# A change to a kernel

A Trainium2 kernel in raw Bass. Each change is traced through the code before it is run; then its result is given, and at the end why.

## The inputs

From the reference program:

~~~python
kernel_name = 'mk_adj_preln_d1_adj_512_981dc4'
_drawn_inputs = setup_inputs
def setup_inputs(seed: int = 0):
    np.random.seed(seed)
    _w = jnp.asarray
    def _rec_inputs():
        import jax
        import jax.numpy as jnp
        _gk = jax.random.key(seed)
        x = 7.22e-05 + 1 * jax.random.normal(jax.random.fold_in(_gk, 1), (16, 1024, 512), jnp.float32)
        _a = jax.random.bernoulli(jax.random.fold_in(_gk, 2), 0.00390625, (16, 1024, 1024))
        _a = jnp.logical_or(_a, jnp.swapaxes(_a, -1, -2))
        _a = jnp.logical_or(_a, jnp.eye(1024, dtype=bool))
        _af = _a.astype(jnp.float32)
        _af = _af * jax.random.uniform(jax.random.fold_in(_gk, 3), (16, 1024, 1024), jnp.float32, 0.05, 1)
        adj = _af
        return x, adj
    x, adj = _rec_inputs()
    def _L0_gnn_setup():
        import jax, jax.numpy as jnp
        import numpy as np
        B, N, D = (8, 2048, 512)
        key = jax.random.key(seed)
        ks = jax.random.split(key, 8)
        scale = 0.5 / np.sqrt(D)
        x = jax.random.normal(ks[0], (B, N, D), dtype=jnp.float32)
        adj = jax.random.uniform(ks[1], (B, N, N), dtype=jnp.float32)
        Wq_w = jax.random.normal(ks[2], (D, D), dtype=jnp.float32) * scale
        Wk_w = jax.random.normal(ks[3], (D, D), dtype=jnp.float32) * scale
        Wv_w = jax.random.normal(ks[4], (D, D), dtype=jnp.float32) * scale
        Wq_b = jnp.zeros((D,), dtype=jnp.float32)
        Wk_b = jnp.zeros((D,), dtype=jnp.float32)
        Wv_b = jnp.zeros((D,), dtype=jnp.float32)
        return {'x': x, 'adj': adj, 'Wq_w': Wq_w, 'Wq_b': Wq_b, 'Wk_w': Wk_w, 'Wk_b': Wk_b, 'Wv_w': Wv_w, 'Wv_b': Wv_b}
    _L0_gnn_all = _L0_gnn_setup()
    _L0_gnn_in = {k: v for k, v in _L0_gnn_all.items() if k in ('Wq_w', 'Wq_b', 'Wk_w', 'Wk_b', 'Wv_w', 'Wv_b', )}
    del _L0_gnn_all
    return {
        "x": x,
        "adj": adj,
        "L0_gnn_Wq_w": _L0_gnn_in["Wq_w"],
        "L0_gnn_Wq_b": _L0_gnn_in["Wq_b"],
        "L0_gnn_Wk_w": _L0_gnn_in["Wk_w"],
        "L0_gnn_Wk_b": _L0_gnn_in["Wk_b"],
        "L0_gnn_Wv_w": _L0_gnn_in["Wv_w"],
        "L0_gnn_Wv_b": _L0_gnn_in["Wv_b"],
    }
def setup_inputs(seed=0):
    import zlib
    import numpy as np
    out = dict(_drawn_inputs(seed))
    spreads = {'L0_gnn_Wq_b': (0.0, 0.1), 'L0_gnn_Wk_b': (0.0, 0.1), 'L0_gnn_Wv_b': (0.0, 0.1)}
    factors = {}
    for name, (base, spread) in spreads.items():
        noise = np.random.default_rng([zlib.crc32(name.encode()), seed]).standard_normal(out[name].shape)
        drawn = base * np.exp(spread * noise) if base else spread * noise
        out[name] = jnp.asarray(drawn.astype(out[name].dtype))
    for name, factor in factors.items():
        out[name] = (out[name] * factor).astype(out[name].dtype)
    return out
~~~

## The kernel

This version passes the check below. Parts that the changes do not touch are left out, as marked.

~~~python
from contextlib import ExitStack
import concourse.bass as bass
from concourse import mybir
def adjacency_attention_kernel(nc, x, adj, wq, bq, wk, bk, wv, bv, out):
    ALU = mybir.AluOpType
    ACT = mybir.ActivationFunctionType
    AX = mybir.AxisListType
    F32 = mybir.dt.float32
    F32R = mybir.dt.float32r
    P = 128
    EPS = 1e-5
    B, N, D = x.shape
    BANK = 512
    TILES = N // P
    CH = D // P
    HALVES = N // BANK
    TPH = TILES // HALVES
    GROUPS = CH * HALVES
    UNITS = HALVES * TILES
    SQ = 32
    QUADS = P // SQ
    RING = 4
    TOTALS = 5
    LAG = 3
    assert D == BANK and HALVES == 2 and TPH == CH == QUADS == 4 and B % 2 == 0
# ... lines 26 to 41 stand in the diff
    adj_blocks = adj.rearrange("b (Q a c m) (K g j) -> b K g Q c m a j", Q=HALVES, a=QUADS, m=TPH, K=HALVES, g=QUADS)
    with ExitStack() as ctx:
        def sb(name, shape, dt=F32):
            return ctx.enter_context(nc.sbuf_tensor(name, shape, dt))
        def sem(name):
            return ctx.enter_context(nc.semaphore(name))
        mT_hi = sb("mT_hi", [P, CH, D], F32R)
        mT_lo = sb("mT_lo", [P, CH, D], F32R)
        wvT_hi = sb("wvT_hi", [P, CH, D], F32R)
        wvT_lo = sb("wvT_lo", [P, CH, D], F32R)
        hT_hi = sb("hT_hi", [P, CH, N], F32R)
        hT_lo = sb("hT_lo", [P, CH, N], F32R)
        uT_hi = sb("uT_hi", [P, CH, N], F32R)
        uT_lo = sb("uT_lo", [P, CH, N], F32R)
        v_hi = sb("v_hi", [P, TILES, D], F32R)
        v_lo = sb("v_lo", [P, TILES, D], F32R)
        pT_hi = sb("pT_hi", [P, RING, BANK], F32R)
        pT_lo = sb("pT_lo", [P, RING, BANK], F32R)
        xn = sb("xn", [P, BLOCKS, P])
        res = sb("res", [P, TPH, D])
        adj_in = sb("adj_in", [P, HALVES, TILES * QUADS // 2, P])
        prob = sb("prob", [P, RING, BANK])
# ... lines 64 to 70 stand in the diff
        unused = sb("unused", [P, P])
        a_col = sb("a_col", [P, CH])
        bqk = sb("bqk", [P, 1])
# ... lines 74 to 76 left out
        bias_col = sb("bias_col", [P, 2 * CH])
# ... lines 78 to 84 stand in the diff
        var_eps = sb("var_eps", [P, BLOCKS])
        minus_half = sb("minus_half", [P, BLOCKS])
        rstd = sb("rstd", [P, BLOCKS])
        shift = sb("shift", [P, BLOCKS])
        s_block = sb("s_block", [P, BLOCKS])
        s_col = sb("s_col", [P, TILES])
        quad_sum = sb("quad_sum", [P, TILES * QUADS // 2])
        row_inv = sb("row_inv", [P, TILES])
        gathered = sb("gathered", [SQ, QUADS, BLOCKS])
        total = sb("total", [SQ, BLOCKS])
        wk_in = adj_in[:, 0].rearrange("p (c e) q -> p c (e q)", c=CH)
        wq_in = adj_in[:, 1].rearrange("p (c e) q -> p c (e q)", c=CH)
# ... lines 97 to 103 stand in the diff
        biases_loaded = sem("biases_loaded")
# ... lines 105 to 108 left out
        x_loaded = [sem("x_half0_loaded"), sem("x_half1_loaded")]
# ... lines 110 to 112 left out
        consts_ready = sem("consts_ready")
# ... lines 114 to 116 left out
        rstd_ready = sem("rstd_ready")
# ... lines 118 to 120 left out
        mT_done = sem("mT_done")
# ... lines 122 to 129 stand in the diff
        o_done = sem("o_done")
# ... lines 131 to 134 left out
        c_ready = sem("c_ready")
        a_ready = sem("a_ready")
        hT_hi_ready = sem("hT_hi_ready")
        uT_hi_ready = sem("uT_hi_ready")
        v_hi_ready = sem("v_hi_ready")
        exp_ready = sem("exp_ready")
        pT_hi_ready = sem("pT_hi_ready")
# ... lines 142 to 153 stand in the diff
        hT_lo_ready = sem("hT_lo_ready")
        uT_lo_ready = sem("uT_lo_ready")
        v_lo_ready = sem("v_lo_ready")
# ... lines 157 to 162 left out
        quads_gathered = sem("quads_gathered")
        total_ready = sem("total_ready")
        out_ready = sem("out_ready")
        def summed(b, u):
            half, i = divmod(u, TILES)
# ... lines 168 to 192 stand in the diff
            queue.dma_start(wq_in[:, c], wq[c * P:(c + 1) * P, :]).then_inc(wqk_loaded[c], 16)
        def load_wv(queue, c):
# ... lines 195 to 197 left out
        def _(sp):
# ... lines 199 to 225 left out
            def graph(b, following):
# ... lines 227 to 240 left out
                if following:
                    store_out(b, 1)
# ... lines 243 to 261 stand in the diff
            sp.wait_ge(bq_rows_ready, CH)
            sp.wait_ge(bk_rows_ready, CH)
            load_adj(0, 0)
            load_adj(0, 1)
            sp.wait_ge(wvT_done, CH)
            load_res(0, 0)
            with sp.Fori(0, B - 1) as b:
                graph(b, True)
# ... lines 270 to 282 stand in the diff
                    for i in range(TILES):
# ... lines 284 to 293 left out
                        if 2 <= i < 2 + TPH:
                            m = i - 2
                            if m == 0:
                                pool.wait_ge(res_loaded, 16 * HALVES * b + 16 * (half + 1))
# ... lines 298 to 323 stand in the diff
                    pool.wait_ge(wq_bk_ready, c - 1)
                pool.tensor_tensor(wq_bk, wq_bk, wq_rows[c], ALU.add).then_inc(wq_bk_ready, 1)
            def add_bq_row(c):
                pool.wait_ge(bq_rows_ready, c + 1)
                if c > 1:
# ... lines 329 to 341 stand in the diff
            with pool.Fori(0, B - 1) as b:
                graph(b, True)
            graph(B - 1, False)
        @block.scalar
        def _(act):
            def hidden_hi(b, g):
                act.wait_ge(xnT_ready, GROUPS * b + g + 1)
                half, c = divmod(g, CH)
                act.activation(hT_hi[:, c, half * BANK:(half + 1) * BANK], xnT(b, g), ACT.Relu
                               ).then_inc(hT_hi_ready, 1)
            def normalised_relu(blocks, done):
                for n in blocks:
                    act.activation(xn[:, n], xn[:, n], ACT.Relu, bias=shift[:, n:n + 1], scale=rstd[:, n:n + 1]
# ... lines 355 to 365 stand in the diff
            def scaled_wq(c):
# ... lines 367 to 372 left out
            def scaled_wk(c):
                act.wait_ge(wqk_loaded[c], 32)
                act.activation(wk_rows[c], wk_in[:, c], ACT.Copy, scale=bq_col[:, c:c + 1]
                               ).then_inc(bq_rows_ready, 1)
            def weights_hi(e):
                act.wait_ge(mT_done, 1)
                act.activation(mT_hi[:, e].rearrange("q (e p) -> q e p", e=CH),
                               o_ps[:, e].rearrange("q (p e) -> q e p", e=CH), ACT.Copy).then_inc(mT_hi_ready, 1)
            def key_bias_row():
                act.wait_ge(c_done, 1)
                for g in range(QUADS):
                    rows = slice(g * SQ, (g + 1) * SQ)
                    act.activation(c_block[rows, :], o_ps[rows, 0, g * P:(g + 1) * P], ACT.Copy
                                   ).then_inc(c_ready, 1)
            def query_bias():
                act.wait_ge(a_done, 1)
                act.activation(a_col[:, :], o_ps[:, 1, 0:CH], ACT.Copy).then_inc(a_ready, 1)
                act.activation(bqk[:, :], o_ps[:, 1, CH:CH + 1], ACT.Copy).then_inc(a_ready, 1)
                act.wait_ge(a_ready, 2)
            def weight_hi(e):
# ... lines 393 to 403 stand in the diff
                    act.activation(uT_hi[:, c, half * BANK:(half + 1) * BANK], work[:, U_BANK[g]], ACT.Identity,
                                   bias=a_col[:, c:c + 1]).then_inc(uT_hi_ready, 1)
                act.wait_ge(s_ready, b + 1)
# ... lines 407 to 424 left out
                        hidden_hi(b + 1, g)
# ... lines 426 to 471 stand in the diff
            graph(B - 1, False)
# ... lines 473 to 476 left out
        def _(dve):
            def row_stats(blocks):
                for n in blocks:
                    dve.bn_stats(stats[:, n], xn[:, n]).then_inc(stats_done, 1)
            def reduce_gathered(no, count):
                dve.wait_ge(quads_gathered, QUADS * no + QUADS)
                dve.reduce_sum(total[:, 0:count], gathered[:, :, 0:count].rearrange("p g n -> p n g"), axis=AX.X
                               ).then_inc(total_ready, 1)
                dve.wait_ge(total_ready, no + 1)
            def quadrant_total(no, parts, count):
                for g in range(QUADS):
# ... lines 488 to 553 stand in the diff
                    dve.scalar_tensor_tensor(out=unused[:, :], in0=xn[:, n], scalar=0.0, in1=c_block[:, :],
                                             op0=ALU.max, op1=ALU.mult, accum_out=s_block[:, n:n + 1]
# ... lines 556 to 567 stand in the diff
                if g >= 1:
                    dve.wait_ge(hT_lo_ready, GROUPS * b + (g if g < CH else g - RING + 1))
# ... lines 570 to 575 left out
            def hidden_lo(b, g):
                dve.wait_ge(hT_hi_ready, GROUPS * b + g + 1)
                half, c = divmod(g, CH)
                cols = slice(half * BANK, (half + 1) * BANK)
# ... lines 580 to 599 stand in the diff
                for g in groups:
# ... lines 601 to 621 left out
            def reciprocals(b, half, no):
                dve.wait_ge(quad_sum_ready, HALVES * b + half + 1)
                quadrant_total(no, quad_sum, TPH * QUADS)
                sums = total[:, 0:TPH * QUADS].rearrange("p (m a) -> p m a", a=QUADS)
                for a in range(QUADS):
                    rows = slice(a * SQ, (a + 1) * SQ)
                    last = dve.reciprocal(row_inv[rows, half * TPH:(half + 1) * TPH], sums[:, :, a])
                last.then_inc(row_inv_ready, 1)
# ... lines 630 to 640 left out
            def values_lo(b, i):
                dve.wait_ge(v_hi_ready, TILES * b + i + 1)
# ... lines 643 to 653 stand in the diff
                    dve.wait_ge(uT_hi_ready, GROUPS * b + g + 1)
                    half, c = divmod(g, CH)
                    cols = slice(half * BANK, (half + 1) * BANK)
                    dve.scalar_tensor_tensor(out=uT_lo[:, c, cols], in0=work[:, U_BANK[g]],
                                             scalar=a_col[:, c:c + 1], in1=uT_hi[:, c, cols].bitcast(F32),
                                             op0=ALU.add, op1=ALU.subtract).then_inc(uT_lo_ready, 1)
# ... lines 660 to 666 stand in the diff
                            dve.wait_ge(x_loaded[part // 2], 16 * QUADS * b + 2 * 16 * QUADS)
                        row_stats(range(part * TILES, (part + 1) * TILES))
                for u in range(UNITS):
# ... lines 670 to 678 left out
                    dve.tensor_tensor(pT_lo[:, u % RING], prob[:, u % RING], pT_hi[:, u % RING].bitcast(F32),
                                      ALU.subtract).then_inc(pT_lo_ready, 1)
                    if following:
# ... lines 682 to 696 stand in the diff
                    dve.wait_ge(hT_lo_ready, GROUPS * (b + 1) + CH)
# ... lines 698 to 704 stand in the diff
                dve.tensor_tensor(mT_lo[:, e].rearrange("q (e p) -> q e p", e=CH),
                                  o_ps[:, e].rearrange("q (p e) -> q e p", e=CH),
                                  mT_hi[:, e].rearrange("q (e p) -> q e p", e=CH).bitcast(F32), ALU.subtract
                                  ).then_inc(mT_lo_ready, 1)
            def wvT_low(e):
# ... lines 710 to 760 stand in the diff
                graph(b, True)
            graph(B - 1, False)
        @block.tensor
        def _(pe):
            def product(out_ps, lhs_hi, lhs_lo, rhs_hi, rhs_lo, first, last):
# ... lines 766 to 781 stand in the diff
# ... lines 782 to 792 left out
            def weighted_sum(b, u):
                half, i = divmod(u, TILES)
                pe.wait_ge(pT_lo_ready, UNITS * b + u + 1)
                for m in range(TPH):
                    if half and i == 0:
                        pe.wait_ge(out_ready, TILES * b + m + 1)
                    last = product(o_ps[:, m], pT_hi[:, u % RING, m * P:(m + 1) * P],
                                   pT_lo[:, u % RING, m * P:(m + 1) * P],
# ... lines 801 to 829 stand in the diff
                    if g < 4:
                        pe.wait_ge(v_lo_ready, TILES * b + TILES - 3 + g)
# ... lines 832 to 846 left out
            def key_bias_row():
                pe.wait_ge(mT_lo_ready, 1)
                pe.wait_ge(wk_bq_ready, CH - 1)
                pe.matmul(o_ps[:, 0], ones[:, :], wk_bq, start=True, stop=True).then_inc(c_done, 1)
# ... lines 851 to 861 left out
            def weight_product(c, outs=range(CH)):
                pe.wait_ge(wqk_loaded[c], 32)
                for e in outs:
                    last = pe.matmul(o_ps[:, e], by_feature(wk_in, c)[:, e], wq_in[:, c],
                                     start=(c == 0), stop=(c == CH - 1))
                if c == CH - 1 and outs.stop == CH:
                    last.then_inc(mT_done, 1)
            def transpose_wv(e):
                for c in range(CH):
# ... lines 871 to 900 stand in the diff
                graph(b, True)
# ... lines 902 to 919 left out
~~~

## The check

Each version is built for the chip and then run in the instruction-level simulator with its race detector on. The run must end, and the outputs must be finite and agree with the reference within bounds. A version can fail by a data race, a semaphore race, a deadlock, NaN or inf, wrong values, a read of memory that it has not written, or a refusal by the build. The simulator fills memory that was never written with NaN and refuses most reads of bytes that still belong to an earlier tile.

## Change 1, to the kernel above

~~~diff
--- before.py
+++ after.py
@@ -26,16 +26,14 @@
     BLOCKS = TILES * QUADS
     FIRST_PART, SECOND_PART = slice(0, BANK // 2), slice(BANK // 2, BANK)
     BPH = BLOCKS // HALVES
-    FIRST_EACH = QUADS // 2
     WARM_UP = 7
     FIRST_NORMALISED, NORMALISED_EACH = 8, 4
     U_BANK = [(3, 0, 1, 2)[g % 4] for g in range(GROUPS)]
     V_BANK = U_BANK
-    MEAN_AT, VAR_AT = 64, 128
-    WV_BANK = (0, 1, 3, 0)
-    SUM_BANK_0 = 2
+    WV_BANK = (0, 1, 2, 0)
     BIAS_BANK = 3
-    EARLY = 4
+    FIRST_V_BANK = [(3, 0)[i % 2] for i in range(TILES)]
+    XT_BANK = (3, 1, 2, 1, 2, 1, 2, 1)
     x_blocks = x.rearrange("b (M a c m) (g j) -> b M g c m a j", M=HALVES, a=QUADS, m=TPH, g=QUADS)
     x_rows = x.rearrange("b (M p m) d -> b p M (m d)", p=P, m=TPH)
     out_rows = out.rearrange("b (M p m) d -> b p M (m d)", p=P, m=TPH)
@@ -64,7 +62,6 @@
         e_sb = sb("e_sb", [P, 2, BANK])
         prob_sum = sb("prob_sum", [P, BANK])
         ident = sb("ident", [P, P])
-        fold = sb("fold", [P, P])
         c_block = sb("c_block", [P, P])
         bv_rep = sb("bv_rep", [P, D])
         spare = sb("spare", [P, BANK])
@@ -78,7 +75,7 @@
         bq_col, bk_col = bias_col[:, 0:CH], bias_col[:, CH:2 * CH]
         stats = sb("stats", [P, BLOCKS, 2, 3])
         means, squares = stats[:, :, :, 1], stats[:, :, :, 2]
-        block_sum = sb("block_sum", [P, BLOCKS])
+        row_sum = sb("row_sum", [P, TILES])
         minus_mean = sb("minus_mean", [P, BLOCKS])
         dev = sb("dev", [P, BLOCKS, 2])
         dev_sq = sb("dev_sq", [P, BLOCKS, 2])
@@ -97,7 +94,7 @@
         wv_in = res
         wk_bq, wq_bk = e_sb[:, 0], e_sb[:, 1]
         wk_rows = (wk_bq, prob[:, 2], prob[:, 3], spare[:, :])
-        wq_rows = (wq_bk, prob_sum[:, :], prob[:, 2], prob[:, 3])
+        wq_rows = (wq_bk, prob_sum[:, :], prob[:, 0], prob[:, 1])
         work = ctx.enter_context(nc.psum_tensor("work", [P, 4, BANK], F32))
         o_ps = ctx.enter_context(nc.psum_tensor("o_ps", [P, TPH, BANK], F32))
         wqk_loaded = [sem(f"wqk{c}_loaded") for c in range(CH)]
@@ -122,8 +119,6 @@
         c_done = sem("c_done")
         a_done = sem("a_done")
         wvT_done = sem("wvT_done")
-        mean_done = sem("mean_done")
-        var_done = sem("var_done")
         uT_done = sem("uT_done")
         v_done = sem("v_done")
         scores_done = sem("scores_done")
@@ -142,12 +137,11 @@
         bq_bk_ready = sem("bq_bk_ready")
         wvT_lo_ready = sem("wvT_lo_ready")
         stats_done = sem("stats_done")
-        mean_sum_ready = sem("mean_sum_ready")
+        first_stats_done = sem("first_stats_done")
         var_step_done = sem("var_step_done")
-        var_sum_ready = sem("var_sum_ready")
         var_ready = sem("var_ready")
         xn_ready = sem("xn_ready")
-        first_xn_by_scalar = sem("first_xn_by_scalar")
+        first_xn_ready = sem("first_xn_ready")
         xnT_ready = sem("xnT_ready")
         s_block_ready = sem("s_block_ready")
         s_ready = sem("s_ready")
@@ -168,25 +162,24 @@
             return (TILES - 1) * (HALVES * b + half) + max(i, 1)
         def norm_no(b, half=None):
             return b + HALVES if half is None else half + 1
-        def norm_blocks(half=None):
-            return slice(0, BLOCKS) if half is None else slice(half * BPH, (half + 1) * BPH)
+        def first_tiles(half):
+            return slice(half * TPH, (half + 1) * TPH)
+        def total_no(b, k):
+            return TOTALS * b + k - 1
         def xn_normalised(b, blocks):
-            return BLOCKS * b + blocks - TILES * FIRST_EACH
-        def first_by_vector(i):
-            return range(QUADS * i, QUADS * i + FIRST_EACH)
-        def first_by_scalar(i):
-            return range(QUADS * i + FIRST_EACH, QUADS * (i + 1))
+            return BLOCKS * (b - 1) + blocks
+        def first_row(i):
+            half, m = divmod(i, TPH)
+            return xn[:, half * BPH:(half + 1) * BPH].rearrange("p (m e) j -> p m (e j)", m=TPH)[:, m]
         def tile_cols(i):
             return slice(i * P, (i + 1) * P)
         def xnT(b, g):
             return spare[:, :] if g < CH else prob[:, g % RING]
-        def first_xnT(i):
-            return prob[:, i % 2]
         block = ctx.enter_context(nc.Block())
-        def load_first_x(queue, half, g):
-            queue.dma_start(xn[g * SQ:(g + 1) * SQ, half * BPH:(half + 1) * BPH]
-                            .rearrange("c (m a) j -> c m a j", m=TPH),
-                            x_blocks[0, half, g]).then_inc(x_loaded[half], 16)
+        def load_first_x(queue, i):
+            half, m = divmod(i, TPH)
+            queue.dma_start(first_row(i), x_rows[0, :, half].rearrange("p (m d) -> p m d", d=D)[:, m]
+                            ).then_inc(x_loaded[half], 16)
         def load_wk(queue, c):
             queue.dma_start(wk_in[:, c], wk[c * P:(c + 1) * P, :]).then_inc(wqk_loaded[c], 16)
         def load_wq(queue, c):
@@ -243,19 +236,19 @@
                     load_res(b + 1, 0)
                 else:
                     store_last_tiles()
-            load_wk(sp, 0)
-            load_wq(sp, 0)
-            for g in range(2):
-                load_first_x(sp, 0, g)
-            load_wk(sp, 1)
-            load_wq(sp, 1)
+            for c in range(2):
+                load_wk(sp, c)
+                load_wq(sp, c)
+            for i in range(TPH):
+                load_first_x(sp, i)
+            load_wk(sp, 2)
+            load_wq(sp, 2)
             load_wv(sp, 0)
             load_wv(sp, 2)
-            for c in range(2, CH):
-                load_wk(sp, c)
-                load_wq(sp, c)
-            for g in range(QUADS):
-                load_first_x(sp, 1, g)
+            load_wk(sp, 3)
+            load_wq(sp, 3)
+            for i in range(TPH, TILES):
+                load_first_x(sp, i)
             sp.dma_start(bv_rep[:, :], bv.rearrange("(a d) -> a d", a=1).partition_broadcast(P)
                          ).then_inc(bv_loaded, 16)
             sp.wait_ge(mT_done, 1)
@@ -270,13 +263,13 @@
             graph(B - 1, False)
         @block.gpsimd
         def _(pool):
-            def reciprocal_std(b, half=None):
-                pool.wait_ge(var_ready, norm_no(b, half))
-                cols = norm_blocks(half)
+            def reciprocal_std(no, cols):
+                pool.wait_ge(var_ready, no)
                 pool.tensor_tensor(rstd[:, cols], var_eps[:, cols], minus_half[:, cols], ALU.pow
                                    ).then_inc(rstd_ready, 1)
-            def shifts(blocks):
-                pool.tensor_tensor(shift[:, blocks], minus_mean[:, blocks], rstd[:, blocks], ALU.mult
+            def shifts(no, cols):
+                pool.wait_ge(rstd_ready, no)
+                pool.tensor_tensor(shift[:, cols], minus_mean[:, cols], rstd[:, cols], ALU.mult
                                    ).then_inc(shift_ready, 1)
             def graph(b, following):
                 for half in range(HALVES):
@@ -298,26 +291,17 @@
                             pool.tensor_tensor(res[:, m], res[:, m], bv_rep[:, :], ALU.add
                                                ).then_inc(res_bv_ready, 1)
                         if following and u == TILES - 2:
-                            reciprocal_std(b + 1)
-                            pool.wait_ge(rstd_ready, norm_no(b + 1))
-                            shifts(norm_blocks())
+                            reciprocal_std(norm_no(b + 1), slice(0, BLOCKS))
+                            shifts(norm_no(b + 1), slice(0, BLOCKS))
             pool.memset(ones[:, :], 1.0).then_inc(consts_ready, 1)
             pool.memset(ident[:, :], 0.0).then_inc(consts_ready, 1)
             pool.memset(minus_half[:, :], -0.5).then_inc(consts_ready, 1)
-            pool.memset(fold[:, :], 0.0).then_inc(consts_ready, 1)
-            pool.wait_ge(consts_ready, 4)
+            pool.wait_ge(consts_ready, 3)
             pool.affine_select(out=ident[:, :], in_=ident[:, :], compare_op=ALU.not_equal, fill=1.0,
                                base=0, pattern=[[-1, P]], channel_multiplier=1).then_inc(consts_ready, 1)
-            fold_blocks = fold[:, :].rearrange("p (a r) -> p a r", r=SQ)
-            for a in range(QUADS):
-                pool.affine_select(out=fold_blocks, in_=fold_blocks, compare_op=ALU.not_equal, fill=1.0,
-                                   base=-a * SQ, pattern=[[0, QUADS], [-1, SQ]], channel_multiplier=1
-                                   ).then_inc(consts_ready, 1)
-                pool.wait_ge(consts_ready, 6 + a)
             def first_normalisation(half):
-                reciprocal_std(0, half)
-                pool.wait_ge(rstd_ready, half + 1)
-                shifts(norm_blocks(half))
+                reciprocal_std(half + 1, first_tiles(half))
+                shifts(half + 1, first_tiles(half))
             def add_bk_row(c):
                 pool.wait_ge(bk_rows_ready, c + 1)
                 if c > 1:
@@ -329,13 +313,11 @@
                     pool.wait_ge(wk_bq_ready, c - 1)
                 pool.tensor_tensor(wk_bq, wk_bq, wk_rows[c], ALU.add).then_inc(wk_bq_ready, 1)
             add_bq_row(1)
+            first_normalisation(0)
             add_bk_row(1)
-            first_normalisation(0)
-            pool.wait_ge(hT_lo_ready, 2)
+            first_normalisation(1)
             add_bq_row(2)
             add_bq_row(3)
-            first_normalisation(1)
-            pool.wait_ge(hT_lo_ready, TILES)
             add_bk_row(2)
             add_bk_row(3)
             pool.wait_ge(bv_loaded, 16)
@@ -355,11 +337,15 @@
                                    ).then_inc(done, 1)
             def first_normalised(i):
                 act.wait_ge(shift_ready, i // TPH + 1)
-                normalised_relu(first_by_scalar(i), first_xn_by_scalar)
+                act.activation(first_row(i), first_row(i), ACT.Relu, bias=shift[:, i:i + 1], scale=rstd[:, i:i + 1]
+                               ).then_inc(first_xn_ready, 1)
             def first_hidden_hi(i):
                 act.wait_ge(xnT_ready, i + 1)
-                act.activation(hT_hi[:, :, tile_cols(i)], first_xnT(i).rearrange("p (c r) -> p c r", c=CH), ACT.Relu
-                               ).then_inc(hT_hi_ready, 1)
+                act.activation(hT_hi[:, :, tile_cols(i)], work[:, XT_BANK[i]].rearrange("p (c r) -> p c r", c=CH),
+                               ACT.Copy).then_inc(hT_hi_ready, 1)
+            def first_values_hi(i):
+                act.wait_ge(v_done, i + 1)
+                act.activation(v_hi[:, i], work[:, FIRST_V_BANK[i]], ACT.Copy).then_inc(v_hi_ready, 1)
             def values_hi(b, i):
                 act.wait_ge(v_done, TILES * b + i + 1)
                 act.activation(v_hi[:, i], work[:, V_BANK[i]], ACT.Copy).then_inc(v_hi_ready, 1)
@@ -393,11 +379,8 @@
                 act.wait_ge(wvT_done, e + 1)
                 act.activation(wvT_hi[:, e], work[:, WV_BANK[e]], ACT.Copy).then_inc(wvT_hi_ready, 1)
             def graph(b, following, first=False):
-                for i in range(TILES):
-                    if not first or i >= EARLY:
-                        values_hi(b, i)
-                if first:
-                    query_bias()
+                for i in range(0 if first else TILES):
+                    values_hi(b, i)
                 for g in range(GROUPS):
                     act.wait_ge(uT_done, GROUPS * b + g + 1)
                     half, c = divmod(g, CH)
@@ -426,46 +409,44 @@
             for n, bias in enumerate((bq, bk)):
                 act.dma_start(bias_rows[n * CH:(n + 1) * CH, :], bias.rearrange("(c p) -> c p", p=P)
                               ).then_inc(biases_loaded, 16)
-            for g in range(2, QUADS):
-                load_first_x(act, 0, g)
             act.wait_ge(biasT_done, 1)
             act.activation(bias_col[:, :], work[:, BIAS_BANK, 0:2 * CH], ACT.Copy).then_inc(biasT_ready, 1)
             act.wait_ge(biasT_ready, 1)
             for c in range(2):
                 scaled_wk(c)
                 scaled_wq(c)
-            for e in range(3):
-                weight_hi(e)
+            weight_hi(0)
             first_normalised(0)
+            weight_hi(1)
+            first_normalised(1)
+            weight_hi(2)
+            first_hidden_hi(0)
             weight_hi(3)
-            first_normalised(1)
-            first_hidden_hi(0)
-            scaled_wk(2)
-            scaled_wk(3)
             first_normalised(2)
             first_hidden_hi(1)
             first_normalised(3)
+            first_hidden_hi(2)
+            scaled_wk(2)
+            scaled_wk(3)
+            first_hidden_hi(3)
+            weights_hi(0)
+            first_normalised(4)
             scaled_wq(2)
-            first_hidden_hi(2)
-            weights_hi(0)
-            first_hidden_hi(3)
+            first_normalised(5)
             scaled_wq(3)
-            values_hi(0, 0)
-            weights_hi(1)
-            first_normalised(4)
-            first_normalised(5)
-            first_hidden_hi(4)
-            values_hi(0, 1)
             first_normalised(6)
-            first_hidden_hi(5)
-            values_hi(0, 2)
-            first_normalised(7)
-            first_hidden_hi(6)
-            values_hi(0, 3)
+            for i in range(TPH):
+                first_values_hi(i)
+                first_hidden_hi(TPH + i)
+                if i == 0:
+                    first_normalised(7)
+                else:
+                    weights_hi(i)
+            first_values_hi(4)
             key_bias_row()
-            first_hidden_hi(7)
-            weights_hi(2)
-            weights_hi(3)
+            for i in range(5, TILES):
+                first_values_hi(i)
+            query_bias()
             graph(0, True, first=True)
             with act.Fori(1, B - 1) as b:
                 graph(b, True)
@@ -488,66 +469,61 @@
                     dve.tensor_copy(gathered[:, g, 0:count], parts[g * SQ:(g + 1) * SQ, 0:count]
                                     ).then_inc(quads_gathered, 1)
                 reduce_gathered(no, count)
-            def mean_sums(b, half=None):
-                blocks = norm_blocks(half)
-                dve.wait_ge(stats_done, BLOCKS * b + blocks.stop)
-                dve.reduce_sum(block_sum[:, blocks], means[:, blocks], axis=AX.X).then_inc(mean_sum_ready, 1)
             def gathered_mean_sums(b):
                 dve.wait_ge(stats_done, BLOCKS * b + BLOCKS)
                 for g in range(QUADS):
                     dve.reduce_sum(gathered[:, g], means[g * SQ:(g + 1) * SQ], axis=AX.X).then_inc(quads_gathered, 1)
-            def deviations(b, bank, half=None):
-                step = [4 * (norm_no(b, half) - 1)]
-                def then_wait(ins):
-                    step[0] = step[0] + 1
-                    ins.then_inc(var_step_done, 1)
-                    dve.wait_ge(var_step_done, step[0])
+            def then_wait(ins, no):
+                ins.then_inc(var_step_done, 1)
+                dve.wait_ge(var_step_done, no)
+            def deviations(b):
+                step = 4 * (norm_no(b) - 1)
                 parts = 2 * QUADS
-                blocks = norm_blocks(half)
-                count = blocks.stop - blocks.start
-                if bank is None:
-                    reduce_gathered(TOTALS * (b - 1) + 1, BLOCKS)
-                    for g in range(QUADS):
-                        last = dve.tensor_scalar(minus_mean[g * SQ:(g + 1) * SQ, :], total[:, :],
-                                                 -1.0 / parts, None, ALU.mult)
-                else:
-                    dve.wait_ge(mean_done, norm_no(b, half))
-                    last = dve.tensor_scalar(minus_mean[:, blocks],
-                                             bank[:, MEAN_AT + blocks.start:MEAN_AT + blocks.stop],
+                reduce_gathered(total_no(b - 1, 1), BLOCKS)
+                for g in range(QUADS):
+                    last = dve.tensor_scalar(minus_mean[g * SQ:(g + 1) * SQ, :], total[:, :],
                                              -1.0 / parts, None, ALU.mult)
-                then_wait(last)
-                then_wait(dve.tensor_tensor(dev[:, blocks], means[:, blocks],
-                                            minus_mean[:, blocks].unsqueeze(2).broadcast_to([P, count, 2]), ALU.add))
-                then_wait(dve.scalar_tensor_tensor(out=dev_sq[:, blocks], in0=dev[:, blocks], scalar=float(D // parts),
-                                                   in1=dev[:, blocks], op0=ALU.mult, op1=ALU.mult))
-                then_wait(dve.tensor_tensor(dev_sq[:, blocks], dev_sq[:, blocks], squares[:, blocks], ALU.add))
-                if bank is None:
-                    dve.wait_ge(total_ready, TOTALS * (b - 1) + 2)
-                    for g in range(QUADS):
-                        dve.reduce_sum(gathered[:, g], dev_sq[g * SQ:(g + 1) * SQ], axis=AX.X
-                                       ).then_inc(quads_gathered, 1)
-                else:
-                    dve.reduce_sum(block_sum[:, blocks], dev_sq[:, blocks], axis=AX.X).then_inc(var_sum_ready, 1)
-            def variance(b, bank, half=None):
-                blocks = norm_blocks(half)
-                if bank is None:
-                    reduce_gathered(TOTALS * (b - 1) + 2, BLOCKS)
-                    for g in range(QUADS):
-                        last = dve.tensor_scalar(var_eps[g * SQ:(g + 1) * SQ, :], total[:, :],
-                                                 1.0 / D, EPS, ALU.mult, ALU.add)
-                else:
-                    dve.wait_ge(var_done, norm_no(b, half))
-                    last = dve.tensor_scalar(var_eps[:, blocks], bank[:, VAR_AT + blocks.start:VAR_AT + blocks.stop],
+                then_wait(last, step + 1)
+                then_wait(dve.tensor_tensor(dev[:, :], means[:, :],
+                                            minus_mean[:, :].unsqueeze(2).broadcast_to([P, BLOCKS, 2]), ALU.add),
+                          step + 2)
+                then_wait(dve.scalar_tensor_tensor(out=dev_sq[:, :], in0=dev[:, :], scalar=float(D // parts),
+                                                   in1=dev[:, :], op0=ALU.mult, op1=ALU.mult), step + 3)
+                then_wait(dve.tensor_tensor(dev_sq[:, :], dev_sq[:, :], squares[:, :], ALU.add), step + 4)
+                dve.wait_ge(total_ready, total_no(b - 1, 1) + 1)
+                for g in range(QUADS):
+                    dve.reduce_sum(gathered[:, g], dev_sq[g * SQ:(g + 1) * SQ], axis=AX.X
+                                   ).then_inc(quads_gathered, 1)
+            def variance(b):
+                reduce_gathered(total_no(b - 1, 2), BLOCKS)
+                for g in range(QUADS):
+                    last = dve.tensor_scalar(var_eps[g * SQ:(g + 1) * SQ, :], total[:, :],
                                              1.0 / D, EPS, ALU.mult, ALU.add)
                 last.then_inc(var_ready, 1)
-            def normalise(blocks):
-                for n in blocks:
-                    dve.tensor_scalar(xn[:, n], xn[:, n], minus_mean[:, n:n + 1], rstd[:, n:n + 1],
-                                      ALU.add, ALU.mult).then_inc(xn_ready, 1)
+            def first_stats(half):
+                dve.wait_ge(x_loaded[half], 16 * QUADS)
+                for i in range(half * TPH, (half + 1) * TPH):
+                    dve.bn_stats(stats[:, i], first_row(i)).then_inc(stats_done, QUADS)
+            def first_variances(half):
+                tiles = first_tiles(half)
+                step = 4 * half
+                dve.wait_ge(stats_done, BPH * (half + 1))
+                dve.reduce_sum(row_sum[:, tiles], means[:, tiles], axis=AX.X).then_inc(first_stats_done, 1)
+                dve.wait_ge(first_stats_done, 2 * half + 1)
+                then_wait(dve.tensor_scalar(minus_mean[:, tiles], row_sum[:, tiles], -1.0 / 2, None, ALU.mult), step + 1)
+                then_wait(dve.tensor_tensor(dev[:, tiles], means[:, tiles],
+                                            minus_mean[:, tiles].unsqueeze(2).broadcast_to([P, TPH, 2]), ALU.add),
+                          step + 2)
+                then_wait(dve.scalar_tensor_tensor(out=dev_sq[:, tiles], in0=dev[:, tiles], scalar=float(D // 2),
+                                                   in1=dev[:, tiles], op0=ALU.mult, op1=ALU.mult), step + 3)
+                then_wait(dve.tensor_tensor(dev_sq[:, tiles], dev_sq[:, tiles], squares[:, tiles], ALU.add), step + 4)
+                dve.reduce_sum(row_sum[:, tiles], dev_sq[:, tiles], axis=AX.X).then_inc(first_stats_done, 1)
+                dve.wait_ge(first_stats_done, 2 * half + 2)
+                dve.tensor_scalar(var_eps[:, tiles], row_sum[:, tiles], 1.0 / D, EPS, ALU.mult, ALU.add
+                                  ).then_inc(var_ready, 1)
             def key_terms(b, blocks):
                 for n in blocks:
                     if n == 0:
-                        dve.wait_ge(c_ready, QUADS)
                         dve.wait_ge(xn_ready, xn_normalised(b, BLOCKS))
                     else:
                         dve.wait_ge(s_block_ready, BLOCKS * b + n)
@@ -556,12 +532,23 @@
                                              ).then_inc(s_block_ready, 1)
             def key_bias(b):
                 dve.wait_ge(s_block_ready, BLOCKS * b + BLOCKS)
-                quadrant_total(TOTALS * b, s_block, BLOCKS)
+                quadrant_total(total_no(b, 0), s_block, BLOCKS)
                 sums = total[:, :].rearrange("p (i a) -> p i a", a=QUADS)
                 for a in range(QUADS):
                     rows = slice(a * SQ, (a + 1) * SQ)
                     last = dve.tensor_scalar(s_col[rows, :], sums[:, :, a], bqk[0:SQ, 0:1], None, ALU.add)
                 last.then_inc(s_ready, 1)
+            def first_key_terms(i):
+                if i == 0:
+                    dve.wait_ge(c_done, 1)
+                else:
+                    dve.wait_ge(s_block_ready, QUADS * i)
+                dve.scalar_tensor_tensor(out=spare[:, :], in0=first_row(i), scalar=0.0, in1=o_ps[:, 0],
+                                         op0=ALU.max, op1=ALU.mult, accum_out=s_block[:, i:i + 1]
+                                         ).then_inc(s_block_ready, QUADS)
+            def first_key_bias():
+                dve.wait_ge(s_block_ready, BLOCKS)
+                dve.tensor_scalar(s_col[:, :], s_block[:, 0:TILES], bqk[:, 0:1], None, ALU.add).then_inc(s_ready, 1)
             def transpose_xn(b, g):
                 half, c = divmod(g, CH)
                 dve.wait_ge(xn_ready, xn_normalised(b, BPH * (half + 1)))
@@ -580,20 +567,15 @@
                 dve.scalar_tensor_tensor(out=hT_lo[:, c, cols], in0=xnT(b, g), scalar=0.0,
                                          in1=hT_hi[:, c, cols].bitcast(F32), op0=ALU.max, op1=ALU.subtract
                                          ).then_inc(hT_lo_ready, 1)
-            def first_transpose(i):
-                dve.wait_ge(xn_ready, FIRST_EACH * (i + 1))
-                dve.wait_ge(first_xn_by_scalar, FIRST_EACH * (i + 1))
-                if i >= 2:
-                    dve.wait_ge(hT_lo_ready, i - 1)
-                blocks = xn[:, QUADS * i:QUADS * (i + 1)].rearrange("p n (r e) -> p e n r", e=CH)
-                dve.transpose(first_xnT(i).rearrange("p (e n c) -> p e n c", e=CH, c=SQ), blocks
-                              ).then_inc(xnT_ready, 1)
             def first_hidden_lo(i):
                 dve.wait_ge(hT_hi_ready, i + 1)
-                dve.scalar_tensor_tensor(out=hT_lo[:, :, tile_cols(i)],
-                                         in0=first_xnT(i).rearrange("p (c r) -> p c r", c=CH), scalar=0.0,
-                                         in1=hT_hi[:, :, tile_cols(i)].bitcast(F32), op0=ALU.max, op1=ALU.subtract
-                                         ).then_inc(hT_lo_ready, 1)
+                dve.tensor_tensor(hT_lo[:, :, tile_cols(i)],
+                                  work[:, XT_BANK[i]].rearrange("p (c r) -> p c r", c=CH),
+                                  hT_hi[:, :, tile_cols(i)].bitcast(F32), ALU.subtract).then_inc(hT_lo_ready, 1)
+            def first_values_lo(i):
+                dve.wait_ge(v_hi_ready, i + 1)
+                dve.tensor_tensor(v_lo[:, i], work[:, FIRST_V_BANK[i]], v_hi[:, i].bitcast(F32),
+                                  ALU.subtract).then_inc(v_lo_ready, 1)
             def hidden_half(b, half):
                 groups = range(half * CH, (half + 1) * CH)
                 transpose_xn(b, groups[0])
@@ -643,11 +625,8 @@
                 dve.tensor_tensor(v_lo[:, i], work[:, V_BANK[i]], v_hi[:, i].bitcast(F32),
                                   ALU.subtract).then_inc(v_lo_ready, 1)
             def graph(b, following, first=False):
-                for i in range(TILES):
-                    if not first:
-                        values_lo(b, i)
-                    elif i + EARLY < TILES:
-                        values_lo(b, i + EARLY)
+                for i in range(0 if first else TILES):
+                    values_lo(b, i)
                     key_terms(b, range(i * QUADS, (i + 1) * QUADS))
                 dve.wait_ge(a_ready, 2)
                 for g in range(GROUPS):
@@ -660,7 +639,10 @@
                     if g < 2:
                         transpose_adj(b, g)
                     if g == CH:
-                        key_bias(b)
+                        if first:
+                            first_key_bias()
+                        else:
+                            key_bias(b)
                     if following and g >= CH:
                         part = g - CH
                         if part in (0, 2):
@@ -682,15 +664,15 @@
                         if u == 0:
                             gathered_mean_sums(b + 1)
                         if u == 3:
-                            deviations(b + 1, None)
+                            deviations(b + 1)
                         if u == 5:
-                            variance(b + 1, None)
+                            variance(b + 1)
                         if u >= UNITS - CH:
                             hidden_lo(b + 1, u - (UNITS - CH))
                     if u == TILES:
                         quadrant_sums(b, 0)
                     if u == TILES + 1:
-                        reciprocals(b, 0, TOTALS * b + (3 if following else 1))
+                        reciprocals(b, 0, total_no(b, 3 if following else 1))
                     if u == TILES + LAG - 1:
                         results(b, 0)
                 if following:
@@ -698,7 +680,7 @@
                 quadrant_sums(b, 1)
                 if following:
                     hidden_half(b + 1, 1)
-                reciprocals(b, 1, TOTALS * b + (4 if following else 2))
+                reciprocals(b, 1, total_no(b, 4 if following else 2))
                 results(b, 1, last_in_parts=not following)
             def weights_lo(e):
                 dve.wait_ge(mT_hi_ready, e + 1)
@@ -710,51 +692,30 @@
                 dve.wait_ge(wvT_hi_ready, e + 1)
                 dve.tensor_tensor(wvT_lo[:, e], work[:, WV_BANK[e]], wvT_hi[:, e].bitcast(F32), ALU.subtract
                                   ).then_inc(wvT_lo_ready, 1)
-            sum_bank = work[:, SUM_BANK_0]
-            dve.wait_ge(x_loaded[0], 16 * QUADS)
-            row_stats(range(BPH))
-            mean_sums(0, 0)
+            first_stats(0)
+            first_variances(0)
             dve.wait_ge(biasT_ready, 1)
             dve.scalar_tensor_tensor(out=unused[:, 0:CH], in0=bq_col, scalar=1.0, in1=bk_col,
                                      op0=ALU.mult, op1=ALU.mult, accum_out=bq_bk[:, 0:1]).then_inc(bq_bk_ready, 1)
-            deviations(0, sum_bank, 0)
-            variance(0, sum_bank, 0)
             for e in range(3):
                 wvT_low(e)
-            dve.wait_ge(rstd_ready, 1)
-            normalise(first_by_vector(0))
-            first_transpose(0)
+            first_stats(1)
+            first_hidden_lo(0)
             wvT_low(3)
-            normalise(first_by_vector(1))
-            first_hidden_lo(0)
-            first_transpose(1)
-            normalise(first_by_vector(2))
-            first_hidden_lo(1)
-            dve.wait_ge(x_loaded[1], 16 * QUADS)
-            row_stats(range(BPH, BLOCKS))
-            mean_sums(0, 1)
-            first_transpose(2)
-            deviations(0, sum_bank, 1)
-            normalise(first_by_vector(3))
-            first_hidden_lo(2)
-            variance(0, sum_bank, 1)
-            first_transpose(3)
-            first_hidden_lo(3)
+            first_variances(1)
+            for i in range(1, TPH):
+                first_hidden_lo(i)
             weights_lo(0)
-            values_lo(0, 0)
-            dve.wait_ge(rstd_ready, 2)
-            normalise(first_by_vector(TPH))
+            for i in range(TPH):
+                first_values_lo(i)
+                first_hidden_lo(TPH + i)
+                if i > 0:
+                    weights_lo(i)
             for i in range(TPH, TILES):
-                first_transpose(i)
-                if i + 1 < TILES:
-                    normalise(first_by_vector(i + 1))
-                else:
-                    values_lo(0, TPH - 1)
-                first_hidden_lo(i)
-                if i in (TPH + 1, TPH + 2):
-                    values_lo(0, i - TPH)
-            for e in range(1, CH):
-                weights_lo(e)
+                first_values_lo(i)
+                first_key_terms(2 * (i - TPH))
+                first_key_terms(2 * (i - TPH) + 1)
+            dve.wait_ge(c_ready, QUADS)
             dve.wait_ge(bq_bk_ready, 1)
             graph(0, True, first=True)
             with dve.Fori(1, B - 1) as b:
@@ -766,16 +727,6 @@
                 pe.matmul(out_ps, lhs_hi, rhs_hi, start=first, stop=False)
                 pe.matmul(out_ps, lhs_hi, rhs_lo, start=False, stop=False)
                 return pe.matmul(out_ps, lhs_lo, rhs_hi, start=False, stop=last)
-            def fold_blocks(bank, at, half):
-                blocks = norm_blocks(half)
-                return pe.matmul(bank[:, at + blocks.start:at + blocks.stop], fold[:, :], block_sum[:, blocks],
-                                 start=True, stop=True)
-            def fold_means(b, bank, half=None):
-                pe.wait_ge(mean_sum_ready, norm_no(b, half))
-                fold_blocks(bank, MEAN_AT, half).then_inc(mean_done, 1)
-            def fold_variances(b, bank, half=None):
-                pe.wait_ge(var_sum_ready, norm_no(b, half))
-                fold_blocks(bank, VAR_AT, half).then_inc(var_done, 1)
             def scores(b, u):
                 if u < 2:
                     pe.wait_ge(uT_lo_ready, GROUPS * b + U_BANK.index(u, 4) + 1)
@@ -801,29 +752,46 @@
                                    v_hi[:, i], v_lo[:, i], i == 0, i == TILES - 1)
                     if i == TILES - 1:
                         last.then_inc(o_done, 1)
-            def graph(b, following, first=False):
+            def transpose_x(i):
+                pe.wait_ge(first_xn_ready, i + 1)
+                if i >= 3:
+                    pe.wait_ge(hT_lo_ready, i - 1)
+                for c in range(CH):
+                    last = pe.transpose(work[:, XT_BANK[i], c * P:(c + 1) * P],
+                                        first_row(i).rearrange("p (r e) -> p e r", e=CH)[:, c], ident[:, :])
+                last.then_inc(xnT_ready, 1)
+            def first_values():
                 for i in range(TILES):
-                    if first:
-                        pe.wait_ge(hT_lo_ready, i + 1)
-                    elif i % TPH == 0:
+                    pe.wait_ge(hT_lo_ready, i + 1)
+                    if i >= 2:
+                        pe.wait_ge(v_lo_ready, i - 1)
+                    rows = slice(i * P, (i + 1) * P)
+                    for c in range(CH):
+                        last = product(work[:, FIRST_V_BANK[i]], hT_hi[:, c, rows], hT_lo[:, c, rows],
+                                       wvT_hi[:, c], wvT_lo[:, c], c == 0, c == CH - 1)
+                    last.then_inc(v_done, 1)
+                    if i < TPH:
+                        transpose_x(TPH + i)
+                    if i == 4:
+                        key_bias_row()
+                query_bias()
+                pe.wait_ge(v_lo_ready, TILES)
+            def values(b):
+                for i in range(TILES):
+                    if i % TPH == 0:
                         pe.wait_ge(hT_lo_ready, GROUPS * b + CH * (i // TPH + 1))
                     if i >= 4:
                         pe.wait_ge(v_lo_ready, TILES * b + i - 3)
                     rows = slice(i * P, (i + 1) * P)
-                    if first and i == 3:
-                        pe.wait_ge(var_ready, HALVES)
                     for c in range(CH):
                         last = product(work[:, V_BANK[i]], hT_hi[:, c, rows], hT_lo[:, c, rows],
                                        wvT_hi[:, c], wvT_lo[:, c], c == 0, c == CH - 1)
-                        if first and i == 0 and c == 2:
-                            fold_means(0, work[:, SUM_BANK_0], 1)
-                        if first and i == 1 and c == 1:
-                            fold_variances(0, work[:, SUM_BANK_0], 1)
                     last.then_inc(v_done, 1)
-                    if first and i == 4:
-                        key_bias_row()
+            def graph(b, following, first=False):
                 if first:
-                    query_bias()
+                    first_values()
+                else:
+                    values(b)
                 pe.wait_ge(mT_lo_ready, CH)
                 for g in range(GROUPS):
                     half, c_out = divmod(g, CH)
@@ -871,30 +839,34 @@
                     last = pe.transpose(work[:, WV_BANK[e], c * P:(c + 1) * P], by_feature(wv_in, c)[:, e],
                                         ident[:, :])
                 last.then_inc(wvT_done, 1)
-            sum_bank = work[:, SUM_BANK_0]
             pe.wait_ge(consts_ready, 1)
             for _ in range(WARM_UP):
                 pe.matmul(work[:, 0, 0:P], ones[:, :], ones[:, :], start=True, stop=True)
             weight_product(0, range(3))
-            pe.wait_ge(consts_ready, 9)
+            pe.wait_ge(consts_ready, 4)
             pe.wait_ge(biases_loaded, 32)
             pe.transpose(work[:, BIAS_BANK, 0:2 * CH], bias_rows[:, :], ident[0:2 * CH, 0:2 * CH]
                          ).then_inc(biasT_done, 1)
             weight_product(0, range(3, CH))
-            weight_product(1, range(3))
-            fold_means(0, sum_bank, 0)
-            weight_product(1, range(3, CH))
+            weight_product(1)
+            weight_product(2, range(2))
             pe.wait_ge(wv_loaded, 32)
-            transpose_wv(0)
-            fold_variances(0, sum_bank, 0)
-            transpose_wv(1)
+            for e in range(3):
+                transpose_wv(e)
+            weight_product(2, range(2, CH))
             pe.wait_ge(biasT_ready, 1)
-            transpose_wv(2)
-            weight_product(2, range(2))
+            transpose_x(0)
             pe.wait_ge(wvT_lo_ready, 1)
             transpose_wv(3)
-            weight_product(2, range(2, CH))
-            weight_product(3, range(CH))
+            weight_product(3, range(1))
+            pe.wait_ge(wvT_lo_ready, 2)
+            transpose_x(1)
+            weight_product(3, range(1, 2))
+            pe.wait_ge(wvT_lo_ready, 3)
+            transpose_x(2)
+            weight_product(3, range(2, 3))
+            transpose_x(3)
+            weight_product(3, range(3, CH))
             pe.wait_ge(wvT_lo_ready, CH)
             graph(0, True, first=True)
             with pe.Fori(1, B - 1) as b:
~~~

### Trace

1. The hunks in order:
   - Constants: FIRST_EACH, EARLY, SUM_BANK_0, MEAN_AT and VAR_AT go. WV_BANK becomes (0,1,2,0). FIRST_V_BANK alternates 3,0. XT_BANK is (3,1,2,1,2,1,2,1).
   - Buffers: `fold` goes, `row_sum` replaces `block_sum`, and wq_rows 2 and 3 move to prob 0 and 1.
   - Semaphores: mean_done, var_done and the sum semaphores go. first_stats_done and first_xn_ready arrive.
   - Helpers: total_no, xn_normalised, first_row. load_first_x now moves whole rows, all on SP.
   - Pool: two-argument reciprocal and shifts, consts_ready now reaching 4, a new start order.
   - ACT: whole-row normalisation, PSUM-sourced hidden_hi, first_values_hi, a new order.
   - DVE: row statistics, first_key_terms into `spare`, first_key_bias, a new order.
   - PE: transpose_x, first_values, values, and transposes interleaved with weight_product.

2. Is the row layout the same permutation? The old row is M*512 + a*128 + c*4 + m. The new one is M*512 + p*4 + m, with p = 32a + c. Tile i = 4M+m and column p agree. The old feature g*128 + 4r' + e lies on hT partition 32g+r', chunk e, so feature = 4*partition + e. The new `"p (r e) -> p e r"` gives 4r+e. Layouts agree.

3. Statistics. `bn_stats` of 512 elements gives two groups of 256, so the mean is the sum of two means / 2. The variance is 256*dev² plus the squares, over D, as written with `float(D // 2)`. stats_done goes up by 4 for 8 tiles: 16 at half 0 and 32 at half 1, matching `BPH * (half + 1)` and the later 32*b+32. var_step_done ends at 8, and graph 1 starts from 4*(3-1) = 8. var_ready ends at 2, with the next at 3. The second write of row_sum follows the waited steps that read it, so neither RAW nor WAR is open on DVE.

4. Totals. Graph 0 has no key_bias total. total_no(0,1..4) is 0..3 and key_bias(1) gets 5+0-1 = 4. The next are 5, 6, 7, 8, then 9. The last graph uses k=0,1,2, consecutive. xn_ready has no increments for the first graph's own x, and xn_normalised(1,16) = 16 matches increments coming only from the in-graph normalisation.

5. Constants and loads. Pool increments consts_ready by three memsets, waits 3, and one affine_select makes 4. PE waits 4 before using ident. minus_half lies under the wait of 3. Each x half receives four DMAs of 16 = 64, which first_stats waits for.

6. Work banks. Bias uses bank 3, and `biasT_ready` precedes transpose_x(0) in bank 3. wv 0,1,2 use banks 0,1,2. wv 3 reuses bank 0 after wvT_lo 1, x1 reuses bank 1 after wvT_lo 2, and x2 reuses bank 2 after wvT_lo 3. x3 reuses bank 1 and waits hT_lo 2, so x1's low part is read. In general x_i waits i-1, covering x_(i-2). Value 0 takes bank 3 after hT_lo 1; value 1 takes bank 0 after wvT_lo 4. Value 2 waits v_lo 1 and value 7 waits v_lo 6. Before uT, hT_lo 8 and v_lo 8 are both met. No slot is overwritten early.

7. Could the reordered queues deadlock?
   - ACT runs wv_hi 0, norm 0, wv_hi 1, norm 1, wv_hi 2, hidden 0, wv_hi 3. PE needs norm 0 before x0, then wvT_lo 1 before wv 3. DVE supplies wvT_lo 1 to 3 before hidden_lo 0.
   - norm 2 follows wv_hi 3 and x2 follows wv 3. x3 needs norm 3 and hT_lo 2, and DVE reaches hidden_lo 1 after first_variances(1), which needs only loaded x.
   - Pool needs bq_rows 2 first, supplied before weight_hi(0). Its second normalisation needs var_ready 2, which is independent of mT.
   - Middle trip: value 0, x4 (norm 4, hT_lo 3), values_hi 0, hidden_hi 4, values_lo 0, hidden_lo 4. x6 then needs hT_lo 5, now given. x7 needs norm 7, issued by ACT at i=0, and hT_lo 6, given at i=1.
   - Last trip: value 4, then PE key_bias_row needs mT_lo 1 and wk_bq 3; Pool rows 2 and 3 need ACT's scaled_wk, issued earlier. Value 7 needs v_lo 6, which DVE gives after key terms 0 to 3, and those need only c_done. The printed waits advance. The body of scaled_wq is left out.

8. Is `spare` free as scratch? It held wk_rows[3], read by Pool's add_bq_row(3). PE key_bias_row waits `wk_bq_ready, CH - 1`, and DVE waits c_done before its first write. Successive writes wait s_block_ready 4i. first_key_bias waits 32. prob 0 and 1 have no earlier startup user; their Pool reads feed wq_bk, consumed by PE query_bias, whose wait lines are left out.

9. Key term value. The matmul with ones puts c, all 512 columns, on every partition of o_ps[:,0], and first_row is in feature order. One accumulation gives the row's full dot product; bqk is copied on all partitions. Whether bqk is the same on all of them rests on PE lines left out; the old code used `bqk[0:SQ, 0:1]` for all quadrants, and a product with replicated ones would serve both. s_block receives 8×4 = 32 increments. One SBUF and one PSUM input are legal on VectorE.

10. Are two engines in o_ps[:,0] together? After c_done, ACT key_bias_row reads `o_ps[rows, 0, ...]` and DVE first_key_terms reads `in1=o_ps[:, 0]`. Nothing orders these reads, and both become ready at nearly the same time. The Trainium skill's PSUM page says that reads by two engines of one bank and quadrant at once also raise a collision on silicon. Both accesses are reads, so no bytes depend on their order; this suspicion stays open for a checker that counts bank sharing between reads. The write side is ordered: PE waits mT_lo 1 before writing. The next writer, weighted_sum, follows pT_lo from DVE after its s_block wait of 32 and its `c_ready, QUADS` wait.

11. Is xn kept until used? ACT normalises after shift_ready, hence after bn_stats. PE transposes after first_xn_ready. DVE key terms come after hT_hi_ready 8, which follows xnT_ready 8. The store of graph 1's x rests on SP waits left out; s_block 16 would cover tiles 0 to 3 and 32 all of them, the same meaning as the old counts. mT_done is incremented once, by the range(3,4) call.

12. No arithmetic, count or slot fault was found. The riskiest new access is the DVE read of o_ps[:,0] beside ACT's read. Its data are closed by `dve.wait_ge(c_done, 1)` and, towards the next write, by PE's wait for `pT_lo_ready`, with ACT's reads closed through `dve.wait_ge(c_ready, QUADS)`. A pass is forecast, with the unordered shared-bank reads of step 10 as the main way to a failure of class B.

Verdict before the run: it passes the check (chance of passing: 66 in 100).

### Result

The version failed with a data race.

~~~text
PsumBankConflict: PSUM bank conflict (core 0): DVE READ(o_ps) and the earlier Activation READ(o_ps) both use PSUM bank 4, partitions 0-31, and nothing orders them: the earlier instruction is Activation instruction #41 and engine DVE is only synchronized with Activation instructions through #40.
Prior Instruction I-583 : ACT Activation wait:S[c_done]>=1 out=[dt.float32@c_block_set:[[128, 32], [1, 128]]] in=[dt.float32@o_ps_set:[[2048, 32], [1, 128]], 0, 1, 0] func=ActivationFunctionType.Copy  update:S[c_ready]++1
Current Instruction I-1180 : DVE TensorScalarPtr out=[dt.float32@spare_set:[[512, 128], [1, 512]], dt.float32@s_block_set:[[32, 128], [1, 1]]] in=[dt.float32@xn_set:[[4096, 128], [1, 512]], 0, dt.float32@o_ps_set:[[2048, 128], [1, 512]]] op0=AluOpType.max reverse0=False op1=AluOpType.mult reverse1=False apply_transpose=False is_tensor_scalar_addr=False is_scalar_tensor_tensor=True is_tensor_tensor_scan=False negate_second_output=False  update:S[s_block_ready]+=4
~~~

## Trying a fix

Step 10 found this pair: I-583 is the first copy of ACT's `key_bias_row`, I-1180 is `first_key_terms(0)`, and both need only `c_done`. DVE must wait for all four `c_ready` increments before its first read; its later `dve.wait_ge(c_ready, QUADS)` comes too late.

~~~diff
--- before.py
+++ after.py
@@ -541,5 +541,5 @@
             def first_key_terms(i):
                 if i == 0:
-                    dve.wait_ge(c_done, 1)
+                    dve.wait_ge(c_ready, QUADS)
                 else:
                     dve.wait_ge(s_block_ready, QUADS * i)
~~~

All four ACT reads now end before DVE's first key-term read of `o_ps[:, 0]`, and ACT's own wait for `c_done` carries the order after PE's write. No cycle appears: ACT reaches `key_bias_row` after `first_values_hi(4)`, which needs no key term, and PE needs only `mT_lo_ready` 1 and `wk_bq_ready` 3. The remaining risk is a second fault that this stop hid, likely in the query-bias waits left out or in the value of `bqk`. Chance of passing: 86 in 100.

The patched version passed the check.

The pass confirms that the order is complete, that the wait closes no cycle in the simulator, and that the values agree; the patched version was not run on a chip. It cures the fault. DVE's first key term gives up its overlap with ACT's four copies, and no less would do, since that read spans all 128 partitions. The later `dve.wait_ge(c_ready, QUADS)` stays and is now redundant.

## Why change 1 failed

Two engines on one PSUM bank and 32-partition quadrant must be ordered, reads against reads included: the message and the Trainium skill's PSUM page both say so. Before the change, `key_terms` waited for `c_ready` and read `c_block` in SBUF, so DVE never met ACT in that bank there. On a chip, overlapping reads raise `PSUM_COLLISION` and mostly return wrong data; whether these would overlap was not run.

The trace in hindsight. Step 10 found the exact pair and then went wrong: "Both accesses are reads, so no bytes depend on their order". The PSUM page it cites says that colliding readers mostly get wrong data and that the run ends with status 1004. The step left the suspicion open, and step 12 still forecast a pass.

The printed code settled it: `dve.wait_ge(c_ready, QUADS)` stands after all eight `first_key_terms` calls. Step 12 named that wait as closing ACT's reads towards the next write, but it closes nothing between the two reads, which step 10 had already found unordered.

Step 7 miscounts: DVE gives v_lo 6 in `first_values_lo(5)`, which follows key terms 0 and 1 only, not 0 to 3; its finding of no deadlock does not depend on this. Step 11's claim about "graph 1's x" rests, as the step itself says, on SP waits that are left out.

To carry over. When a change makes a second engine read a PSUM bank directly, look for a wait, or a chain of waits through other engines, that puts one reader after the other. A shared wait on the producer does not order the two readers, and two reads of one bank and quadrant already conflict.
